# A change to a kernel

A Trainium2 kernel in raw Bass. Each change is traced through the code before it is run; then its result is given, and at the end why.

## The inputs

From the reference program:

~~~python
kernel_name = 'mk_conv_attn_hybrid_d2_conv_nchw128_r4_2dc75a'
~~~

The reference program's inputs, by name, type and shape:

~~~text
x: float32 [4, 32, 16, 16]
L0_conv_W_fc: float32 [32, 32]
L0_conv_b_fc: float32 [32]
L0_conv_gamma: float32 [32]
L0_conv_beta: float32 [32]
L1_ffn_sigma: float32 [16]
L1_ffn_phi: float32 [1024, 16]
L1_ffn_M_u: float32 [4, 3, 32, 32]
L1_ffn_M_phi_plus: float32 [4, 16, 32, 32]
L1_ffn_M_phi_minus: float32 [4, 16, 32, 32]
L1_ffn_log_weights: float32 [4]
L1_ffn_gumbel: float32 [4]
~~~

## The kernel

This version passes the check below. Parts that the changes do not touch are left out, as marked.

~~~python
from contextlib import ExitStack
import numpy as np
import concourse.bass as bass
from concourse import mybir
ALU = mybir.AluOpType
ACT = mybir.ActivationFunctionType
F32 = mybir.dt.float32
F16 = mybir.dt.float16
I32 = mybir.dt.int32
AX_X = mybir.AxisListType.X
B, C, T = 4, 32, 256
P = B * C
HT = T // 2
NX = 4
K = 16
NTAU = 3
PH = P // C
PA = P // C
NM = T // PH
NS = NM // PA
NG = 4
EG = C // NG
PAD = PH
BN_EPS = 1e-5
GN_EPS = 1e-5
LN_EPS = 1e-5
RADIUS2 = 16.0 ** 2
USCALE = 256.0
PTOP = 2.0 ** 15
TINY = 1e-15
IDENT, CENTER, SAME_C, REP_K = (n * P for n in range(4))
SIGN = 4 * P
COL32 = SIGN + 2
BMASK = COL32 + B
NCONST = BMASK + B * 6
P_BIAS, P_GAMMA, P_BETA, P_SIGMA, P_LOGW, P_GUMBEL = 0, 1, 2, 3, 4, 4 + NX
P_EXPERT = P_GUMBEL + NX
P_RANK = P_EXPERT + NX
P_LENS = P_RANK + NX
P_WT = P_LENS + NX
NSMALL = P_WT + P
WARM_START, WARM_SILU, WARM_STD, WARM_Z, WARM_XM, WARM_LAST, WARM_U = 10, 2, 2, 1, 1, 1, 2
def stu_hybrid_kernel(nc, x, consts, small, mfilt, phi, mu, out):
    with ExitStack() as ctx:
        def sb(name, shape, dt=F32):
            return ctx.enter_context(nc.sbuf_tensor(name, shape, dt))
        sems = {}
        def sem(name):
            if name not in sems:
                sems[name] = ctx.enter_context(nc.semaphore("s_" + name))
            return sems[name]
        bank = [ctx.enter_context(nc.psum_tensor(f"bank{i}", [P, 512], F32)) for i in range(4)]
        quad = ctx.enter_context(nc.psum_tensor("quad", [P, 4, 512], F32))
        chainA, chainB, gbank = bank[0], bank[1], (bank[2][:, :], bank[3][:, :])
        x_sb = sb("x_sb", [P, T])
        cst = sb("cst", [P, NCONST])
        ident16 = sb("ident16", [P, P], F16)
        sml = sb("sml", [P, NSMALL])
        m_sb = sb("m_sb", [P, C * C])
        junk = sb("junk", [P, C * C])
        phi_sb = sb("phi_sb", [P, T])
        phis = sb("phis", [P, T])
        mu_sb = sb("mu_sb", [P, NX, C])
        mumix = sb("mumix", [P, NX, C])
        mtap = sb("mtap", [P, C])
        neghalf = sb("neghalf", [P, P], F16)
        maskhalf = sb("maskhalf", [P, B], F16)
        hq = sb("hq", [P, 2, T], F16)
# ... lines 69 to 73 left out
        eps = sb("eps", [P, 4])
# ... lines 75 to 84 left out
        hsq = sb("hsq", [P, T])
        thr = sb("thr", [P, 2, B])
        hb = sb("hb", [P, T])
        hgraph = sb("hgraph", [P, B, 2, T])
        deg = sb("deg", [P, 2, B])
        rdeg = sb("rdeg", [P, 2, B])
        rdegc = sb("rdegc", [P, T])
        xe = sb("xe", [P, 2, P])
        edget = sb("edget", [P, 2, B, C])
        conv = sb("conv", [P, T])
        bnst = sb("bnst", [P, B, 6])
        y = sb("y", [P, T])
        th = sb("th", [P, T])
        silu = sb("silu", [P, T])
        x1 = sb("x1", [P, T])
        wo = sb("wo", [P, T])
        xm = sb("xm", [P, T])
# ... lines 102 to 115 left out
        res = sb("res", [P, T])
        ident = cst[:, IDENT:IDENT + P]
        logits, expl, soft, ranked, wts, onehot = (lg[:, n * NX:(n + 1) * NX] for n in range(6))
        (lmax, lsum, smax, ws, sig, sc_m, isc, p2_m, phimax, lrec, bnd, fmax, rowm, mul1, q1, bp, wsc, scm,
         length) = (tiny[:, n:n + 1] for n in range(19))
        mean, var, gstd, grstd = (st[:, n:n + 1] for n in range(4))
        bnaff = sb("bnaff", [P, 9])
        bstd, brstd, ba2, bb2, gamma2, beta2, nmean = (bnaff[:, n + 2:n + 3] for n in range(7))
        rs6 = sb("rs6", [P, 6])
        cs6 = sb("cs6", [P, 6])
        block = ctx.enter_context(nc.Block())
        mixbank = (gbank[0], chainB[:, :])
        gacc = tuple(acc.rearrange("p (s e a) -> p s e a", e=EG, a=PA)
                     for acc in (gbank[0], gbank[1], chainB[:, :], gbank[0]))
        backbank = (chainB, chainA)
        @block.sync
        def _(sp):
            sp.dma_start(x_sb[:, :], x).then_inc(sem("x_in"), 16)
            sp.dma_start(phi_sb[:, :], phi).then_inc(sem("phi_in"), 16)
            sp.dma_start(m_sb[:, :], mfilt).then_inc(sem("m_in"), 16)
            sp.dma_start(cst[:, :], consts).then_inc(sem("const_in"), 16)
            sp.dma_start(mu_sb[:, :, :], mu.rearrange("p (i f) -> p i f", i=NX)).then_inc(sem("mu_in"), 16)
            for half in range(2):
                t = slice(HT * half, HT * half + HT)
                sp.wait_ge(sem("res"), half + 1)
                sp.dma_start(out[:, t], res[:, t]).then_inc(sem("out"), 16)
            sp.wait_ge(sem("out"), 32)
        @block.gpsimd
        def _(pool):
            step = [0]
            def link(ins):
                step[0] += 1
                ins.then_inc(sem("pool_step"), 1)
                pool.wait_ge(sem("pool_step"), step[0])
            pool.memset(neghalf[:, :], -0.5).then_inc(sem("half"), 1)
            link(pool.memset(maskhalf[:, :], 0.0))
            for b in range(B):
                pool.memset(maskhalf[32 * b:32 * b + 32, b:b + 1], -0.5).then_inc(sem("half"), 1)
            pool.wait_ge(sem("half"), 1 + B)
            pool.memset(u2[:, :, 0:PAD], 0.0).then_inc(sem("zero"), 1)
            pool.memset(ones32[:, :], 1.0).then_inc(sem("ones"), 1)
            pool.iota(tpos[:, :], [[1, T]], base=0, channel_multiplier=0,
                      allow_small_or_imprecise_dtypes=True).then_inc(sem("tpos"), 1)
            pool.wait_ge(sem("small_in"), 16)
            pool.wait_ge(sem("h"), 1)
            pool.tensor_scalar(hb[:, :], h[:, :], sml[:, P_BIAS:P_BIAS + 1], 0.0, ALU.add, ALU.add)\
                .then_inc(sem("hb"), 1)
            pool.wait_ge(sem("phi_in"), 16)
            pool.wait_ge(sem("const_in"), 16)
            pool.tensor_tensor(phis[:, :].rearrange("p (m s) -> p m s", s=2),
                               phi_sb[:, :].rearrange("p (m s) -> p m s", s=2),
                               cst[:, SIGN:SIGN + 2].unsqueeze(1).broadcast_to([P, HT, 2]), ALU.mult)\
                .then_inc(sem("phis"), 1)
            pool.wait_ge(sem("mu_in"), 16)
            pool.wait_ge(sem("wts"), 1)
            link(pool.tensor_tensor(mumix[:, :, :], mu_sb[:, :, :], wts.unsqueeze(2).broadcast_to([P, NX, C]),
                                    ALU.mult))
            link(pool.tensor_tensor(mumix[:, 0:2, :], mumix[:, 0:2, :], mumix[:, 2:4, :], ALU.add))
            pool.tensor_tensor(mtap[:, :], mumix[:, 0, :], mumix[:, 1, :], ALU.add).then_inc(sem("mtap"), 1)
            pool.wait_ge(sem("rowm"), 2)
            pool.wait_ge(sem("scale_m"), 2)
            link(pool.tensor_scalar(mtap[:, :], mtap[:, :], scm, 0.0, ALU.mult, ALU.add))
            pool.wait_ge(sem("tpos"), 1)
            pool.wait_ge(sem("length"), 1)
            pool.tensor_scalar(maskp[:, :], tpos[:, :], length, isc, ALU.is_lt, ALU.mult).then_inc(sem("mask"), 1)
            for q in range(NG):
# ... lines 182 to 184 left out
            link(pool.tensor_scalar(gh[:, 0, :, 0], g0[:, :], 1.0, 0.0, ALU.mult, ALU.add))
            pool.tensor_tensor(gl[:, 0, :, 0], g0[:, :], gh[:, 0, :, 0], ALU.subtract).then_inc(sem("g_ready"), 1)
        @block.scalar
        def _(act):
            act.dma_start(sml[:, 0:P_WT], small[:, 0:P_WT]).then_inc(sem("small_in"), 16)
            act.dma_start(sml[:, P_WT:NSMALL], small[:, P_WT:NSMALL]).then_inc(sem("weight_in"), 16)
            loads = []
            def tables(func):
                loads.append(func)
                act.activation(spare[:, len(loads) - 1:len(loads)], eps[:, 0:1], func)
            def g_high(q):
                act.wait_ge(sem(f"g_psum{q}"), PH)
                act.activation(gh[:, :, EG * q:EG * q + EG, :], gacc[q], ACT.Copy).then_inc(sem(f"g_high{q}"), 1)
            act.wait_ge(sem("eps"), 1)
            tables(ACT.Sqrt)
            act.wait_ge(sem("gn_mv"), 1)
            act.activation(gstd, var, ACT.Sqrt, bias=eps[:, 0:1]).then_inc(sem("gn_std"), 1)
            act.wait_ge(sem("small_in"), 16)
            act.activation(sig, sml[:, P_SIGMA:P_SIGMA + 1], ACT.Sqrt).then_inc(sem("sig"), 1)
            act.wait_ge(sem("sig"), 1)
            act.activation(sig, sig, ACT.Sqrt).then_inc(sem("sig"), 1)
            tables(ACT.Exp)
            act.wait_ge(sem("logits"), 1)
            act.activation(expl, ranked, ACT.Exp, accum_out=lsum).then_inc(sem("expl"), 1)
            act.wait_ge(sem("m_in"), 16)
            act.activation(junk[:, :], m_sb[:, :], ACT.Abs, accum_out=rowm).then_inc(sem("rowm"), 1)
            act.wait_ge(sem("xe_psum"), 1)
            act.activation(xe[:, :, :], gbank[1][:, 0:2 * P].rearrange("p (h f) -> p h f", h=2), ACT.Copy)\
               .then_inc(sem("xe"), 1)
            act.wait_ge(sem("mtap"), 1)
            act.wait_ge(sem("rowm"), 1)
            act.activation(junk[:, 0:C], mtap[:, :], ACT.Abs, accum_out=mul1).then_inc(sem("rowm"), 1)
            tables(ACT.Sqrt)
            act.wait_ge(sem("const_in"), 16)
            act.activation(ident16[:, :], ident, ACT.Copy).then_inc(sem("ident16"), 1)
            act.wait_ge(sem("rdegc_psum"), B)
            act.activation(rdegc[:, :], gbank[1][:, 0:T], ACT.Copy).then_inc(sem("rdegc"), 1)
            for n in range(2):
                act.wait_ge(sem("mix_psum"), n + 1)
                act.activation(mst[:, 16 * n:16 * n + 16, :], mixbank[n].rearrange("p (e d) -> p e d", d=C),
                               ACT.Copy).then_inc(sem("mst"), 1)
            act.wait_ge(sem("bn_mv"), 1)
            act.activation(bstd, bnaff[:, 1:2], ACT.Sqrt, bias=eps[:, 1:2]).then_inc(sem("bn_std"), 1)
            tables(ACT.Exp)
            act.wait_ge(sem("halves"), 1)
            act.activation(th[:, :], conv[:, :], ACT.Tanh, scale=ba2, bias=bb2).then_inc(sem("th"), 1)
            tables(ACT.Sqrt)
            act.wait_ge(sem("xm_psum"), 1)
            act.activation(sq[:, :], quad[:, 0, 0:T], ACT.Square).then_inc(sem("sq"), 1)
            act.wait_ge(sem("var_psum"), 1)
            act.activation(std[:, :], chainA[:, T:T + 2 * B], ACT.Sqrt, bias=eps[:, 2:3]).then_inc(sem("std"), 1)
            tables(ACT.Exp)
            g_high(0)
            g_high(1)
            for n in range(2):
                for b in range(B):
                    act.wait_ge(sem(f"scores{b}"), 2)
                    act.activation(e_sb[:, b, n, :], quad[:, b, n * T:(n + 1) * T], ACT.Exp,
                                   accum_out=den[:, n, b:b + 1]).then_inc(sem("exp"), 1)
            tables(ACT.Sqrt)
            act.wait_ge(sem("av"), B)
            act.activation(o_sb[:, :], chainA[:, 0:T], ACT.Copy).then_inc(sem("o"), 1)
            act.wait_ge(sem("xm_psum"), 2)
            act.activation(sq[:, :], quad[:, 0, 0:T], ACT.Square).then_inc(sem("sq"), 1)
            act.wait_ge(sem("var_psum"), 2)
            act.activation(std[:, :], chainA[:, T:T + 2 * B], ACT.Sqrt, bias=eps[:, 3:4], scale=USCALE ** -2)\
# ... lines 251 to 253 left out
            for half in range(2):
                t = slice(HT * half, HT * half + HT)
                act.activation(v2[:, 0, 0:2, t], quad[:, 0:2, t], ACT.Copy).then_inc(sem("v_act"), 1)
            for b in range(2):
                act.wait_ge(sem(f"v_psum{b}"), 2 * PH)
# ... lines 259 to 261 left out
        def _(pe):
            def keep_busy(dst, count):
                for _ in range(count):
                    pe.matmul(dst, busy[:, 0:1].broadcast_to([P, P]), busy[:, 0:1].broadcast_to([P, 512]),
                              start=True, stop=True)
            def turn(dst, src, signal):
                for n in range(2):
                    mm = pe.transpose(dst[:, n * P:(n + 1) * P], src[:, n * P:(n + 1) * P], ident)
                mm.then_inc(sem(signal), 1)
            def turn_rows(dst, rows, signal, halves=(0, 1)):
                for n in halves:
                    for b in range(B):
                        mm = pe.matmul(dst[32 * b:32 * b + 32, n * P:(n + 1) * P],
                                       rows[:, n * B + b:n * B + b + 1].broadcast_to([P, C]), ident,
                                       start=True, stop=True)
                        if n == halves[-1]:
                            mm.then_inc(sem(signal), 1)
            def taps(pair):
                for e in range(EG):
                    for n in pair:
                        r = slice(32 * n, 32 * n + 32)
                        for q in range(PH):
                            mm = pe.matmul(gacc[n][32 * q:32 * q + 32, :, e, :],
                                           mst[r, EG * n + e, :], phis[r, q:T:PH], start=True, stop=True)
                            if e == EG - 1:
                                mm.then_inc(sem(f"g_psum{n}"), 1)
            def mix(n):
                pe.matmul(mixbank[n], rw[:, :], m_sb[:, 512 * n:512 * n + 512], start=True, stop=True)\
                  .then_inc(sem("mix_psum"), 1)
# ... lines 291 to 298 left out
            pe.wait_ge(sem("half"), 1 + B)
            pe.wait_ge(sem("hsq_high"), 1)
            pe.wait_ge(sem("hsq_low"), 1)
            for n in range(2):
                for part in range(2):
                    mm = pe.matmul(gbank[0][:, n * B:(n + 1) * B], hq[:, part, n * HT:(n + 1) * HT],
                                   maskhalf[:, :], start=(part == 0), stop=(part == 1))
            mm.then_inc(sem("sqi_psum"), 1)
            for b in range(B):
                r = slice(32 * b, 32 * b + 32)
                for part in range(2):
                    mm = pe.matmul(quad[:, b, :], neghalf[r, :],
                                   hq[r, part, :].unsqueeze(1).broadcast_to([32, 2, T]),
                                   start=False, stop=(part == 1), skip_group_check=True)
                mm.then_inc(sem(f"gram{b}"), 1)
            pe.wait_ge(sem("weight_in"), 16)
            for n in range(2):
                mm = pe.matmul(gbank[1][:, n * P:(n + 1) * P], h[:, n * HT:(n + 1) * HT], sml[:, P_WT:P_WT + P],
                               start=True, stop=True)
            mm.then_inc(sem("xe_psum"), 1)
            pe.wait_ge(sem("xe"), 1)
            for b in range(B):
                for n in range(2):
                    pe.wait_ge(sem("compare"), 2 * b + n + 1)
                    for half in range(2):
                        mm = pe.matmul(chainA[:, half * P + 32 * b:half * P + 32 * b + 32],
                                       hgraph[:, b, n, half * HT:half * HT + HT], xe[:, n, 32 * b:32 * b + 32],
                                       start=(n == 0 and half == 0), stop=(n == 1), skip_group_check=True)
            mm.then_inc(sem("edge_psum"), 1)
            pe.wait_ge(sem("const_in"), 16)
            pe.wait_ge(sem("rdeg"), 1)
            turn_rows(gbank[1], rdeg[:, :, :].rearrange("p h b -> p (h b)"), "rdegc_psum")
            pe.wait_ge(sem("ones"), 1)
            pe.wait_ge(sem("bp"), 1)
            pe.matmul(gbank[0][:, 2 * B:2 * B + 1], ones32[:, :], bp, start=True, stop=True)\
              .then_inc(sem("bound_psum"), 1)
            pe.wait_ge(sem("edget"), 1)
            for n in range(2):
                for b in range(B):
                    mm = pe.matmul(quad[32 * b:32 * b + 32, 0, 0:T], edget[:, n, b, :], hgraph[:, b, n, :],
                                   start=(n == 0), stop=(n == 1))
                    if n == 1:
                        mm.then_inc(sem("vert_psum"), 1)
            pe.wait_ge(sem("m_in"), 16)
            pe.wait_ge(sem("rw"), 1)
            mix(0)
            mix(1)
            pe.wait_ge(sem("bnst"), 1)
            pe.matmul(chainA[:, 0:B * 6], cst[:, SAME_C:SAME_C + P], bnst[:, :, :].rearrange("p b s -> p (b s)"),
                      start=True, stop=True).then_inc(sem("bn_psum"), 1)
            pe.wait_ge(sem("phis"), 1)
            pe.wait_ge(sem("mst"), 1)
# ... lines 351 to 356 left out
            pe.matmul(quad[:, 0, 0:T], cst[:, CENTER:CENTER + P], silu[:, :], start=False, stop=True)\
              .then_inc(sem("xm_psum"), 1)
            def variance(n_th):
                pe.wait_ge(sem("sq"), n_th)
                for n in range(2):
                    mm = pe.matmul(chainA[:, T + n * B:T + (n + 1) * B], sq[:, n * P:(n + 1) * P],
                                   cst[:, COL32:COL32 + B], start=True, stop=True)
                mm.then_inc(sem("var_psum"), 1)
            keep_busy(quad[:, 2, :], WARM_XM)
            variance(1)
# ... lines 367 to 371 left out
            for b in range(B):
                r = slice(32 * b, 32 * b + 32)
                for n in range(2):
                    pe.matmul(quad[:, b, n * T:(n + 1) * T], z[r, n * HT:(n + 1) * HT], z[r, :],
                              start=True, stop=True).then_inc(sem(f"scores{b}"), 1)
            turn(chainA[:, T:2 * T], z, "zt_psum")
            pe.wait_ge(sem("mst"), 2)
# ... lines 379 to 381 left out
            for n in range(2):
                for b in range(B):
# ... lines 384 to 386 left out
                    if n == 1:
                        mm.then_inc(sem("av"), 1)
                if n == 0:
                    pe.wait_ge(sem("g_low1"), 1)
                    keep_busy(gbank[1], WARM_LAST)
                    pe.wait_ge(sem("rden"), 1)
                    turn_rows(gbank[1], rden[:, :, :].rearrange("p h b -> p (h b)"), "rden_psum0", (0,))
            pe.wait_ge(sem("rden"), 2)
            turn_rows(gbank[1], rden[:, :, :].rearrange("p h b -> p (h b)"), "rden_psum1", (1,))
            pe.wait_ge(sem("x1"), 1)
            pe.matmul(quad[:, 0, 0:T], cst[:, CENTER:CENTER + P], x1[:, :], start=True, stop=False)
            keep_busy(quad[:, 2, :], WARM_U)
            pe.wait_ge(sem("wo"), 1)
            pe.matmul(quad[:, 0, 0:T], cst[:, CENTER:CENTER + P], wo[:, :], start=False, stop=True)\
              .then_inc(sem("xm_psum"), 1)
            keep_busy(quad[:, 2, :], WARM_XM)
            variance(2)
            keep_busy(quad[:, 2, :], WARM_STD)
            pe.wait_ge(sem("rstd"), 2)
            turn_rows(chainA, rstd, "rstdc_psum")
            keep_busy(quad[:, 2, :], WARM_Z)
            def to_phases(part, b, dst):
                for q in range(PH):
                    pe.matmul(dst[32 * q:32 * q + 32, :], ident16[:, 32 * b:32 * b + 32],
                              u2[:, part, PAD - q:PAD - q + T], start=True, stop=True).then_inc(sem(f"v_psum{b}"), 1)
            def convolve(half, g, part, steps, first=False, last=False):
                acc = gbank[half].rearrange("p (b t) -> p b t", b=B)
                for s in steps:
                    begin = HT * half - PH * PA * s
                    lag = max(0, -begin)
                    mm = pe.matmul(acc[:, :, lag:HT], g[:, s, :, :].rearrange("p e a -> p (e a)"),
                                   v2[:, part, :, begin + lag:begin + HT],
                                   start=(first and s == steps[0]), stop=(last and s == steps[-1]),
                                   skip_group_check=True)
                if last:
                    mm.then_inc(sem("stu_psum"), 1)
            def steps(half, zero_last=False):
                order = list(range(NS // 2 * (half + 1)))
                return order[1:] + order[:1] if zero_last else order
# ... lines 426 to 463 left out
        def _(dve):
            step = [0]
            def mark(ins):
                step[0] += 1
                ins.then_inc(sem("dve_step"), 1)
            def settle():
                dve.wait_ge(sem("dve_step"), step[0])
            def link(ins):
                mark(ins)
                settle()
            def g_high(q):
                dve.wait_ge(sem(f"g_psum{q}"), PH)
                dve.tensor_copy(gh[:, :, EG * q:EG * q + EG, :], gacc[q])\
                   .then_inc(sem(f"g_high{q}"), 1)
            def g_low(q):
                part = slice(EG * q, EG * q + EG)
                dve.wait_ge(sem(f"g_high{q}"), 1)
                dve.tensor_tensor(gl[:, :, part, :], gacc[q], gh[:, :, part, :], ALU.subtract)\
                   .then_inc(sem(f"g_low{q}"), 1)
            dve.memset(busy[:, :], 1.0).then_inc(sem("busy"), 1)
            for n, v in enumerate((GN_EPS, BN_EPS, LN_EPS, LN_EPS * USCALE ** -2)):
                ins = dve.memset(eps[:, n:n + 1], v)
            ins.then_inc(sem("eps"), 1)
            dve.wait_ge(sem("x_in"), 16)
            link(dve.bn_stats(rs6[:, :], x_sb[:, :]))
# ... lines 489 to 491 left out
            dve.wait_ge(sem("gn_std"), 1)
            mark(dve.reciprocal(grstd, gstd))
            settle()
            dve.tensor_scalar(h[:, :], x_sb[:, :], mean, grstd, ALU.subtract, ALU.mult).then_inc(sem("h"), 1)
            mark(dve.reduce_max(lmax, logits, AX_X))
            dve.wait_ge(sem("h"), 1)
            dve.tensor_tensor(hsq[:, :], h[:, :], h[:, :], ALU.mult).then_inc(sem("hsq"), 1)
            settle()
            dve.tensor_scalar(ranked, logits, lmax, None, ALU.subtract).then_inc(sem("logits"), 1)
            dve.wait_ge(sem("hsq"), 1)
            dve.tensor_copy(hq[:, 0, :], hsq[:, :]).then_inc(sem("hsq_high"), 1)
            dve.wait_ge(sem("hsq_high"), 1)
            dve.tensor_tensor(hq[:, 1, :], hsq[:, :], hq[:, 0, :], ALU.subtract).then_inc(sem("hsq_low"), 1)
            dve.wait_ge(sem("phi_in"), 16)
            mark(dve.tensor_reduce(phimax, phi_sb[:, :], AX_X, ALU.max, apply_absolute_value=True))
            dve.wait_ge(sem("expl"), 1)
            link(dve.reciprocal(lrec, lsum))
            link(dve.tensor_scalar(soft, expl, lrec, None, ALU.mult))
            link(dve.reduce_max(smax, soft, AX_X))
            link(dve.scalar_tensor_tensor(out=ranked, in0=soft, scalar=smax, in1=sml[:, P_RANK:P_RANK + NX],
                                          op0=ALU.is_equal, op1=ALU.mult))
            link(dve.reduce_max(fmax, ranked, AX_X))
            def compare(b, n):
                dve.wait_ge(sem(f"gram{b}"), 1)
                dve.tensor_scalar(hgraph[:, b, n, :], quad[:, b, n * T:(n + 1) * T], thr[:, n, b:b + 1],
                                  0.0, ALU.is_gt, ALU.add, accum_out=deg[:, n, b:b + 1]).then_inc(sem("compare"), 1)
            dve.wait_ge(sem("sqi_psum"), 1)
            dve.tensor_scalar(thr[:, :, :].rearrange("p h b -> p (h b)"), gbank[0][:, 0:2 * B], -1.0, -RADIUS2 / 2,
                              ALU.mult, ALU.add).then_inc(sem("thr"), 1)
            dve.wait_ge(sem("thr"), 1)
            settle()
            mark(dve.scalar_tensor_tensor(out=wts, in0=ranked, scalar=fmax, in1=soft,
                                          op0=ALU.is_equal, op1=ALU.subtract))
            compare(0, 0)
            settle()
            dve.tensor_tensor(wts, wts, soft, ALU.add).then_inc(sem("wts"), 1)
            compare(0, 1)
            dve.wait_ge(sem("wts"), 1)
            dve.wait_ge(sem("sig"), 2)
            mark(dve.scalar_tensor_tensor(out=wsum[:, 0, :], in0=wts, scalar=sig, in1=sml[:, P_EXPERT:P_EXPERT + NX],
                                          op0=ALU.mult, op1=ALU.mult, accum_out=ws))
            compare(1, 0)
            settle()
            mark(dve.tensor_tensor(q1, ws, phimax, ALU.mult))
            compare(1, 1)
            compare(2, 0)
            compare(2, 1)
            settle()
            dve.wait_ge(sem("rowm"), 2)
            dve.scalar_tensor_tensor(out=bp, in0=rowm, scalar=q1, in1=mul1, op0=ALU.mult, op1=ALU.add)\
               .then_inc(sem("bp"), 1)
            compare(3, 0)
            compare(3, 1)
            dve.wait_ge(sem("compare"), 2 * B)
            dve.reciprocal(rdeg[:, :, :], deg[:, :, :]).then_inc(sem("rdeg"), 1)
            mark(dve.tensor_scalar(onehot, ranked, fmax, None, ALU.is_equal))
            dve.wait_ge(sem("rdeg"), 1)
            dve.wait_ge(sem("edge_psum"), 1)
            dve.tensor_tensor(edget[:, :, :, :], chainA[:, 0:T].rearrange("p (h b c) -> p h b c", h=2, b=B),
                              rdeg[:, :, :].unsqueeze(3).broadcast_to([P, 2, B, C]), ALU.mult)\
               .then_inc(sem("edget"), 1)
            dve.wait_ge(sem("bound_psum"), 1)
            link(dve.tensor_scalar(bnd, gbank[0][:, 2 * B:2 * B + 1], TINY, None, ALU.max))
            link(dve.tensor_scalar(p2_m.bitcast(I32), bnd.bitcast(I32), 0x7F800000, None, ALU.bitwise_and))
            link(dve.reciprocal(sc_m, p2_m))
            link(dve.scalar_tensor_tensor(out=wsc, in0=sc_m, scalar=PTOP / 2, in1=ws, op0=ALU.mult, op1=ALU.mult))
            dve.wait_ge(sem("const_in"), 16)
            dve.tensor_scalar(rw[:, :], cst[:, REP_K:REP_K + P], wsc, None, ALU.mult).then_inc(sem("rw"), 1)
            dve.wait_ge(sem("vert_psum"), B)
            dve.wait_ge(sem("rdegc"), 1)
            dve.tensor_tensor(conv[:, :], quad[:, 0, 0:T], rdegc[:, :], ALU.mult).then_inc(sem("vert"), 1)
            dve.wait_ge(sem("vert"), 1)
            dve.wait_ge(sem("hb"), 1)
            link(dve.tensor_tensor(conv[:, :], conv[:, :], hb[:, :], ALU.add))
            link(dve.bn_stats(cs6[:, :], conv[:, :]))
            dve.tensor_tensor(bnst[:, :, :], cst[:, BMASK:BMASK + B * 6].rearrange("p (b s) -> p b s", b=B),
                              cs6[:, :].unsqueeze(1).broadcast_to([P, B, 6]), ALU.mult).then_inc(sem("bnst"), 1)
            mark(dve.tensor_scalar(gamma2, sml[:, P_GAMMA:P_GAMMA + 1], 0.5, None, ALU.mult))
            mark(dve.tensor_scalar(beta2, sml[:, P_BETA:P_BETA + 1], 0.5, None, ALU.mult))
            dve.scalar_tensor_tensor(out=wsum[:, 1, :], in0=onehot, scalar=1.0, in1=sml[:, P_LENS:P_LENS + NX],
                                     op0=ALU.mult, op1=ALU.mult, accum_out=length).then_inc(sem("length"), 1)
            dve.wait_ge(sem("bn_psum"), 1)
            dve.bn_aggr(bnaff[:, 0:2], chainA[:, 0:B * 6]).then_inc(sem("bn_mv"), 1)
            dve.wait_ge(sem("bn_mv"), 1)
            mark(dve.tensor_scalar(nmean, bnaff[:, 0:1], -1.0, None, ALU.mult))
            dve.wait_ge(sem("bn_std"), 1)
            link(dve.reciprocal(brstd, bstd))
            link(dve.tensor_tensor(ba2, brstd, gamma2, ALU.mult))
            dve.scalar_tensor_tensor(out=bb2, in0=ba2, scalar=nmean, in1=beta2, op0=ALU.mult, op1=ALU.add)\
               .then_inc(sem("halves"), 1)
            dve.wait_ge(sem("halves"), 1)
            dve.tensor_scalar(y[:, :], conv[:, :], ba2, bb2, ALU.mult, ALU.add).then_inc(sem("y"), 1)
            dve.tensor_scalar(isc, p2_m, 2.0 / PTOP / USCALE, None, ALU.mult).then_inc(sem("scale_m"), 1)
            dve.tensor_scalar(scm, sc_m, PTOP / 2, None, ALU.mult).then_inc(sem("scale_m"), 1)
            dve.wait_ge(sem("y"), 1)
            dve.wait_ge(sem("th"), 1)
            dve.scalar_tensor_tensor(out=silu[:, :], in0=th[:, :], scalar=1.0, in1=y[:, :],
                                     op0=ALU.add, op1=ALU.mult).then_inc(sem("silu"), 1)
            dve.wait_ge(sem("silu"), 1)
            dve.tensor_tensor(x1[:, :], silu[:, :], x_sb[:, :], ALU.add).then_inc(sem("x1"), 1)
            dve.wait_ge(sem("sq"), 1)
            dve.tensor_copy(xm[:, :], quad[:, 0, 0:T]).then_inc(sem("xm"), 1)
            dve.wait_ge(sem("std"), 1)
            dve.reciprocal(rstd[:, :], std[:, :]).then_inc(sem("rstd"), 1)
            dve.wait_ge(sem("xm"), 1)
            dve.wait_ge(sem("rstdc_psum"), B)
            dve.tensor_tensor(z[:, :], xm[:, :], chainA[:, 0:T], ALU.mult).then_inc(sem("z"), 1)
            g_low(0)
            dve.wait_ge(sem("zt_psum"), 1)
            dve.tensor_copy(zt[:, :, :, :].rearrange("p h b c -> p (h b c)"), chainA[:, T:2 * T]).then_inc(sem("zt"), 1)
            g_low(1)
            dve.wait_ge(sem("exp"), B)
            dve.reciprocal(rden[:, 0, :], den[:, 0, :]).then_inc(sem("rden"), 1)
            g_high(2)
            dve.wait_ge(sem("exp"), 2 * B)
            dve.reciprocal(rden[:, 1, :], den[:, 1, :]).then_inc(sem("rden"), 1)
            g_low(2)
            dve.wait_ge(sem("o"), 1)
            dve.wait_ge(sem("rden_psum0"), B)
            dve.wait_ge(sem("rden_psum1"), B)
            dve.tensor_tensor(wo[:, :], gbank[1][:, 0:T], o_sb[:, :], ALU.mult).then_inc(sem("wo"), 1)
            dve.wait_ge(sem("wo"), 1)
            dve.tensor_tensor(t2[:, :], wo[:, :], x1[:, :], ALU.add).then_inc(sem("t2"), 1)
            g_high(3)
            dve.wait_ge(sem("sq"), 2)
# ... lines 617 to 665 left out
def kernel(x, L0_conv_W_fc, L0_conv_b_fc, L0_conv_gamma, L0_conv_beta, L1_ffn_sigma, L1_ffn_phi, L1_ffn_M_u,
# ... lines 667 to 673 left out
    small[:, P_BIAS] = np.tile(as_np(L0_conv_b_fc), B)
    small[:, P_GAMMA] = np.tile(as_np(L0_conv_gamma), B)
    small[:, P_BETA] = np.tile(as_np(L0_conv_beta), B)
    small[:, P_SIGMA] = np.tile(as_np(L1_ffn_sigma), P // K)
# ... lines 678 to 683 left out
    phi4 = np.tile(as_np(L1_ffn_phi)[:T].T, (P // K, 1))
# ... lines 685 to 696 left out
    aps = [nc.dram_tensor(n, a.shape, mybir.dt.from_np(a.dtype), kind="ExternalInput").ap() for n, a in ins.items()]
    out = nc.dram_tensor("out", (P, T), F32, kind="ExternalOutput").ap()
# ... lines 699 to 702 left out
~~~

## The check

Each version is built for the chip and then run in the instruction-level simulator with its race detector on. The run must end, and the outputs must be finite and agree with the reference within bounds. A version can fail by a data race, a semaphore race, a deadlock, NaN or inf, wrong values, a read of memory that it has not written, or a refusal by the build. The simulator fills memory that was never written with NaN and refuses most reads of bytes that still belong to an earlier tile.

## Change 1, to the kernel above

~~~diff
--- before.py
+++ after.py
@@ -39,7 +39,7 @@
 P_LENS = P_RANK + NX
 P_WT = P_LENS + NX
 NSMALL = P_WT + P
-WARM_START, WARM_SILU, WARM_STD, WARM_Z, WARM_XM, WARM_LAST, WARM_U = 10, 2, 2, 1, 1, 1, 2
+WARM_START, WARM_SILU, WARM_STD, WARM_Z, WARM_XM, WARM_LAST = 10, 2, 2, 1, 1, 1
 def stu_hybrid_kernel(nc, x, consts, small, mfilt, phi, mu, out):
     with ExitStack() as ctx:
         def sb(name, shape, dt=F32):
@@ -90,8 +90,10 @@
         rdeg = sb("rdeg", [P, 2, B])
         rdegc = sb("rdegc", [P, T])
         xe = sb("xe", [P, 2, P])
+        edgec = sb("edgec", [P, T])
         edget = sb("edget", [P, 2, B, C])
         conv = sb("conv", [P, T])
+        cm = sb("cm", [P, T])
         bnst = sb("bnst", [P, B, 6])
         y = sb("y", [P, T])
         th = sb("th", [P, T])
@@ -119,12 +121,14 @@
         (lmax, lsum, smax, ws, sig, sc_m, isc, p2_m, phimax, lrec, bnd, fmax, rowm, mul1, q1, bp, wsc, scm,
          length) = (tiny[:, n:n + 1] for n in range(19))
         mean, var, gstd, grstd = (st[:, n:n + 1] for n in range(4))
-        bnaff = sb("bnaff", [P, 9])
-        bstd, brstd, ba2, bb2, gamma2, beta2, nmean = (bnaff[:, n + 2:n + 3] for n in range(7))
+        bnaff = sb("bnaff", [P, 7])
+        bvar, brstd, ba2, gamma2, beta2 = (bnaff[:, n + 2:n + 3] for n in range(5))
+        power = sb("power", [P, 1])
         rs6 = sb("rs6", [P, 6])
         cs6 = sb("cs6", [P, 6])
         block = ctx.enter_context(nc.Block())
         mixbank = (gbank[0], chainB[:, :])
+        edgebank = chainB[:, 0:T].rearrange("p (h b c) -> p h b c", h=2, b=B)
         gacc = tuple(acc.rearrange("p (s e a) -> p s e a", e=EG, a=PA)
                      for acc in (gbank[0], gbank[1], chainB[:, :], gbank[0]))
         backbank = (chainB, chainA)
@@ -156,6 +160,7 @@
             pool.memset(ones32[:, :], 1.0).then_inc(sem("ones"), 1)
             pool.iota(tpos[:, :], [[1, T]], base=0, channel_multiplier=0,
                       allow_small_or_imprecise_dtypes=True).then_inc(sem("tpos"), 1)
+            pool.memset(power[:, :], -0.5).then_inc(sem("power"), 1)
             pool.wait_ge(sem("small_in"), 16)
             pool.wait_ge(sem("h"), 1)
             pool.tensor_scalar(hb[:, :], h[:, :], sml[:, P_BIAS:P_BIAS + 1], 0.0, ALU.add, ALU.add)\
@@ -171,8 +176,10 @@
             link(pool.tensor_tensor(mumix[:, :, :], mu_sb[:, :, :], wts.unsqueeze(2).broadcast_to([P, NX, C]),
                                     ALU.mult))
             link(pool.tensor_tensor(mumix[:, 0:2, :], mumix[:, 0:2, :], mumix[:, 2:4, :], ALU.add))
-            pool.tensor_tensor(mtap[:, :], mumix[:, 0, :], mumix[:, 1, :], ALU.add).then_inc(sem("mtap"), 1)
-            pool.wait_ge(sem("rowm"), 2)
+            link(pool.tensor_tensor(mtap[:, :], mumix[:, 0, :], mumix[:, 1, :], ALU.add))
+            pool.wait_ge(sem("bn_var"), 1)
+            pool.wait_ge(sem("power"), 1)
+            pool.tensor_tensor(brstd, bvar, power[:, :], ALU.pow).then_inc(sem("bn_rstd"), 1)
             pool.wait_ge(sem("scale_m"), 2)
             link(pool.tensor_scalar(mtap[:, :], mtap[:, :], scm, 0.0, ALU.mult, ALU.add))
             pool.wait_ge(sem("tpos"), 1)
@@ -199,35 +206,43 @@
             tables(ACT.Sqrt)
             act.wait_ge(sem("gn_mv"), 1)
             act.activation(gstd, var, ACT.Sqrt, bias=eps[:, 0:1]).then_inc(sem("gn_std"), 1)
+            act.wait_ge(sem("h"), 1)
+            act.activation(hq[:, 0, :], h[:, :], ACT.Square).then_inc(sem("hsq_high"), 1)
+            act.activation(hsq[:, :], h[:, :], ACT.Square).then_inc(sem("hsq"), 1)
             act.wait_ge(sem("small_in"), 16)
             act.activation(sig, sml[:, P_SIGMA:P_SIGMA + 1], ACT.Sqrt).then_inc(sem("sig"), 1)
             act.wait_ge(sem("sig"), 1)
             act.activation(sig, sig, ACT.Sqrt).then_inc(sem("sig"), 1)
-            tables(ACT.Exp)
             act.wait_ge(sem("logits"), 1)
             act.activation(expl, ranked, ACT.Exp, accum_out=lsum).then_inc(sem("expl"), 1)
-            act.wait_ge(sem("m_in"), 16)
-            act.activation(junk[:, :], m_sb[:, :], ACT.Abs, accum_out=rowm).then_inc(sem("rowm"), 1)
             act.wait_ge(sem("xe_psum"), 1)
             act.activation(xe[:, :, :], gbank[1][:, 0:2 * P].rearrange("p (h f) -> p h f", h=2), ACT.Copy)\
                .then_inc(sem("xe"), 1)
-            act.wait_ge(sem("mtap"), 1)
+            act.wait_ge(sem("m_in"), 16)
+            act.activation(junk[:, :], m_sb[:, :], ACT.Abs, accum_out=rowm).then_inc(sem("rowm"), 1)
+            def edge_rows(b):
+                r = slice(32 * b, 32 * b + 32)
+                act.wait_ge(sem("edge_psum"), b + 1)
+                act.activation(edgec[r, :], chainA[r, 0:T], ACT.Copy).then_inc(sem("edgec"), 1)
+            edge_rows(0)
+            act.wait_ge(sem("mu_in"), 16)
             act.wait_ge(sem("rowm"), 1)
-            act.activation(junk[:, 0:C], mtap[:, :], ACT.Abs, accum_out=mul1).then_inc(sem("rowm"), 1)
-            tables(ACT.Sqrt)
+            act.activation(junk[:, 0:NX * C], mu_sb[:, :, :].rearrange("p i f -> p (i f)"), ACT.Abs, accum_out=mul1)\
+               .then_inc(sem("rowm"), 1)
+            edge_rows(1)
             act.wait_ge(sem("const_in"), 16)
             act.activation(ident16[:, :], ident, ACT.Copy).then_inc(sem("ident16"), 1)
+            edge_rows(2)
+            edge_rows(3)
             act.wait_ge(sem("rdegc_psum"), B)
             act.activation(rdegc[:, :], gbank[1][:, 0:T], ACT.Copy).then_inc(sem("rdegc"), 1)
             for n in range(2):
                 act.wait_ge(sem("mix_psum"), n + 1)
                 act.activation(mst[:, 16 * n:16 * n + 16, :], mixbank[n].rearrange("p (e d) -> p e d", d=C),
                                ACT.Copy).then_inc(sem("mst"), 1)
-            act.wait_ge(sem("bn_mv"), 1)
-            act.activation(bstd, bnaff[:, 1:2], ACT.Sqrt, bias=eps[:, 1:2]).then_inc(sem("bn_std"), 1)
-            tables(ACT.Exp)
             act.wait_ge(sem("halves"), 1)
-            act.activation(th[:, :], conv[:, :], ACT.Tanh, scale=ba2, bias=bb2).then_inc(sem("th"), 1)
+            act.wait_ge(sem("cm"), 1)
+            act.activation(th[:, :], cm[:, :], ACT.Tanh, scale=ba2, bias=beta2).then_inc(sem("th"), 1)
             tables(ACT.Sqrt)
             act.wait_ge(sem("xm_psum"), 1)
             act.activation(sq[:, :], quad[:, 0, 0:T], ACT.Square).then_inc(sem("sq"), 1)
@@ -316,23 +331,39 @@
                 mm = pe.matmul(gbank[1][:, n * P:(n + 1) * P], h[:, n * HT:(n + 1) * HT], sml[:, P_WT:P_WT + P],
                                start=True, stop=True)
             mm.then_inc(sem("xe_psum"), 1)
+            def edge_sums(b, n):
+                pe.wait_ge(sem("compare"), 2 * b + n + 1)
+                mm = pe.matmul(chainA[32 * b:32 * b + 32, 0:T], xe[:, n, 32 * b:32 * b + 32], hgraph[:, b, n, :],
+                               start=(n == 0), stop=(n == 1))
+                if n == 1:
+                    mm.then_inc(sem("edge_psum"), 1)
+            def turn_edges(b, dst):
+                r = slice(32 * b, 32 * b + 32)
+                pe.wait_ge(sem("edgec"), b + 1)
+                if b:
+                    pe.wait_ge(sem("edget_psum"), b)
+                for n in range(2):
+                    mm = pe.matmul(dst[:, n, :], edgec[r, n * P:(n + 1) * P],
+                                   cst[r, IDENT + 32 * b:IDENT + 32 * b + 32], start=True, stop=True)
+                mm.then_inc(sem("edget_psum"), 1)
             pe.wait_ge(sem("xe"), 1)
-            for b in range(B):
-                for n in range(2):
-                    pe.wait_ge(sem("compare"), 2 * b + n + 1)
-                    for half in range(2):
-                        mm = pe.matmul(chainA[:, half * P + 32 * b:half * P + 32 * b + 32],
-                                       hgraph[:, b, n, half * HT:half * HT + HT], xe[:, n, 32 * b:32 * b + 32],
-                                       start=(n == 0 and half == 0), stop=(n == 1), skip_group_check=True)
-            mm.then_inc(sem("edge_psum"), 1)
             pe.wait_ge(sem("const_in"), 16)
+            edge_sums(0, 0)
+            edge_sums(0, 1)
+            edge_sums(1, 0)
+            for b in range(1, B):
+                edge_sums(b, 1)
+                turn_edges(b - 1, edgebank[:, :, b - 1, :])
+                if b < B - 1:
+                    edge_sums(b + 1, 0)
             pe.wait_ge(sem("rdeg"), 1)
             turn_rows(gbank[1], rdeg[:, :, :].rearrange("p h b -> p (h b)"), "rdegc_psum")
+            turn_edges(B - 1, quad[:, 1, 0:2 * C].rearrange("p (h c) -> p h c", h=2))
             pe.wait_ge(sem("ones"), 1)
             pe.wait_ge(sem("bp"), 1)
             pe.matmul(gbank[0][:, 2 * B:2 * B + 1], ones32[:, :], bp, start=True, stop=True)\
               .then_inc(sem("bound_psum"), 1)
-            pe.wait_ge(sem("edget"), 1)
+            pe.wait_ge(sem("edget"), 2)
             for n in range(2):
                 for b in range(B):
                     mm = pe.matmul(quad[32 * b:32 * b + 32, 0, 0:T], edget[:, n, b, :], hgraph[:, b, n, :],
@@ -395,7 +426,6 @@
             turn_rows(gbank[1], rden[:, :, :].rearrange("p h b -> p (h b)"), "rden_psum1", (1,))
             pe.wait_ge(sem("x1"), 1)
             pe.matmul(quad[:, 0, 0:T], cst[:, CENTER:CENTER + P], x1[:, :], start=True, stop=False)
-            keep_busy(quad[:, 2, :], WARM_U)
             pe.wait_ge(sem("wo"), 1)
             pe.matmul(quad[:, 0, 0:T], cst[:, CENTER:CENTER + P], wo[:, :], start=False, stop=True)\
               .then_inc(sem("xm_psum"), 1)
@@ -495,61 +525,69 @@
             dve.tensor_scalar(h[:, :], x_sb[:, :], mean, grstd, ALU.subtract, ALU.mult).then_inc(sem("h"), 1)
             mark(dve.reduce_max(lmax, logits, AX_X))
             dve.wait_ge(sem("h"), 1)
-            dve.tensor_tensor(hsq[:, :], h[:, :], h[:, :], ALU.mult).then_inc(sem("hsq"), 1)
             settle()
             dve.tensor_scalar(ranked, logits, lmax, None, ALU.subtract).then_inc(sem("logits"), 1)
             dve.wait_ge(sem("hsq"), 1)
-            dve.tensor_copy(hq[:, 0, :], hsq[:, :]).then_inc(sem("hsq_high"), 1)
             dve.wait_ge(sem("hsq_high"), 1)
             dve.tensor_tensor(hq[:, 1, :], hsq[:, :], hq[:, 0, :], ALU.subtract).then_inc(sem("hsq_low"), 1)
             dve.wait_ge(sem("phi_in"), 16)
             mark(dve.tensor_reduce(phimax, phi_sb[:, :], AX_X, ALU.max, apply_absolute_value=True))
-            dve.wait_ge(sem("expl"), 1)
-            link(dve.reciprocal(lrec, lsum))
-            link(dve.tensor_scalar(soft, expl, lrec, None, ALU.mult))
-            link(dve.reduce_max(smax, soft, AX_X))
-            link(dve.scalar_tensor_tensor(out=ranked, in0=soft, scalar=smax, in1=sml[:, P_RANK:P_RANK + NX],
-                                          op0=ALU.is_equal, op1=ALU.mult))
-            link(dve.reduce_max(fmax, ranked, AX_X))
+            dve.wait_ge(sem("sqi_psum"), 1)
+            dve.tensor_scalar(thr[:, :, :].rearrange("p h b -> p (h b)"), gbank[0][:, 0:2 * B], -1.0, -RADIUS2 / 2,
+                              ALU.mult, ALU.add).then_inc(sem("thr"), 1)
             def compare(b, n):
                 dve.wait_ge(sem(f"gram{b}"), 1)
                 dve.tensor_scalar(hgraph[:, b, n, :], quad[:, b, n * T:(n + 1) * T], thr[:, n, b:b + 1],
                                   0.0, ALU.is_gt, ALU.add, accum_out=deg[:, n, b:b + 1]).then_inc(sem("compare"), 1)
-            dve.wait_ge(sem("sqi_psum"), 1)
-            dve.tensor_scalar(thr[:, :, :].rearrange("p h b -> p (h b)"), gbank[0][:, 0:2 * B], -1.0, -RADIUS2 / 2,
-                              ALU.mult, ALU.add).then_inc(sem("thr"), 1)
+            def edges_scaled(first, last, turned):
+                dve.tensor_tensor(edget[:, :, first:last, :], turned,
+                                  rdeg[:, :, first:last].unsqueeze(3).broadcast_to([P, 2, last - first, C]), ALU.mult)\
+                   .then_inc(sem("edget"), 1)
             dve.wait_ge(sem("thr"), 1)
+            compare(0, 0)
+            dve.wait_ge(sem("expl"), 1)
+            mark(dve.reciprocal(lrec, lsum))
+            compare(0, 1)
+            settle()
+            mark(dve.tensor_scalar(soft, expl, lrec, None, ALU.mult))
+            compare(1, 0)
+            settle()
+            mark(dve.reduce_max(smax, soft, AX_X))
+            compare(1, 1)
+            settle()
+            mark(dve.scalar_tensor_tensor(out=ranked, in0=soft, scalar=smax, in1=sml[:, P_RANK:P_RANK + NX],
+                                          op0=ALU.is_equal, op1=ALU.mult))
+            compare(2, 0)
+            settle()
+            mark(dve.reduce_max(fmax, ranked, AX_X))
+            compare(2, 1)
             settle()
             mark(dve.scalar_tensor_tensor(out=wts, in0=ranked, scalar=fmax, in1=soft,
                                           op0=ALU.is_equal, op1=ALU.subtract))
-            compare(0, 0)
+            compare(3, 0)
             settle()
             dve.tensor_tensor(wts, wts, soft, ALU.add).then_inc(sem("wts"), 1)
-            compare(0, 1)
+            compare(3, 1)
             dve.wait_ge(sem("wts"), 1)
             dve.wait_ge(sem("sig"), 2)
             mark(dve.scalar_tensor_tensor(out=wsum[:, 0, :], in0=wts, scalar=sig, in1=sml[:, P_EXPERT:P_EXPERT + NX],
                                           op0=ALU.mult, op1=ALU.mult, accum_out=ws))
-            compare(1, 0)
+            dve.wait_ge(sem("compare"), 2 * B)
+            dve.reciprocal(rdeg[:, :, :], deg[:, :, :]).then_inc(sem("rdeg"), 1)
             settle()
             mark(dve.tensor_tensor(q1, ws, phimax, ALU.mult))
-            compare(1, 1)
-            compare(2, 0)
-            compare(2, 1)
+            dve.wait_ge(sem("rdeg"), 1)
+            dve.wait_ge(sem("edget_psum"), B - 1)
+            edges_scaled(0, B - 1, edgebank[:, :, 0:B - 1, :])
             settle()
             dve.wait_ge(sem("rowm"), 2)
             dve.scalar_tensor_tensor(out=bp, in0=rowm, scalar=q1, in1=mul1, op0=ALU.mult, op1=ALU.add)\
                .then_inc(sem("bp"), 1)
-            compare(3, 0)
-            compare(3, 1)
-            dve.wait_ge(sem("compare"), 2 * B)
-            dve.reciprocal(rdeg[:, :, :], deg[:, :, :]).then_inc(sem("rdeg"), 1)
             mark(dve.tensor_scalar(onehot, ranked, fmax, None, ALU.is_equal))
-            dve.wait_ge(sem("rdeg"), 1)
-            dve.wait_ge(sem("edge_psum"), 1)
-            dve.tensor_tensor(edget[:, :, :, :], chainA[:, 0:T].rearrange("p (h b c) -> p h b c", h=2, b=B),
-                              rdeg[:, :, :].unsqueeze(3).broadcast_to([P, 2, B, C]), ALU.mult)\
-               .then_inc(sem("edget"), 1)
+            mark(dve.tensor_scalar(gamma2, sml[:, P_GAMMA:P_GAMMA + 1], 0.5, None, ALU.mult))
+            mark(dve.tensor_scalar(beta2, sml[:, P_BETA:P_BETA + 1], 0.5, None, ALU.mult))
+            dve.wait_ge(sem("edget_psum"), B)
+            edges_scaled(B - 1, B, quad[:, 1, 0:2 * C].rearrange("p (h b c) -> p h b c", h=2, b=1))
             dve.wait_ge(sem("bound_psum"), 1)
             link(dve.tensor_scalar(bnd, gbank[0][:, 2 * B:2 * B + 1], TINY, None, ALU.max))
             link(dve.tensor_scalar(p2_m.bitcast(I32), bnd.bitcast(I32), 0x7F800000, None, ALU.bitwise_and))
@@ -566,21 +604,19 @@
             link(dve.bn_stats(cs6[:, :], conv[:, :]))
             dve.tensor_tensor(bnst[:, :, :], cst[:, BMASK:BMASK + B * 6].rearrange("p (b s) -> p b s", b=B),
                               cs6[:, :].unsqueeze(1).broadcast_to([P, B, 6]), ALU.mult).then_inc(sem("bnst"), 1)
-            mark(dve.tensor_scalar(gamma2, sml[:, P_GAMMA:P_GAMMA + 1], 0.5, None, ALU.mult))
-            mark(dve.tensor_scalar(beta2, sml[:, P_BETA:P_BETA + 1], 0.5, None, ALU.mult))
             dve.scalar_tensor_tensor(out=wsum[:, 1, :], in0=onehot, scalar=1.0, in1=sml[:, P_LENS:P_LENS + NX],
                                      op0=ALU.mult, op1=ALU.mult, accum_out=length).then_inc(sem("length"), 1)
             dve.wait_ge(sem("bn_psum"), 1)
             dve.bn_aggr(bnaff[:, 0:2], chainA[:, 0:B * 6]).then_inc(sem("bn_mv"), 1)
             dve.wait_ge(sem("bn_mv"), 1)
-            mark(dve.tensor_scalar(nmean, bnaff[:, 0:1], -1.0, None, ALU.mult))
-            dve.wait_ge(sem("bn_std"), 1)
-            link(dve.reciprocal(brstd, bstd))
-            link(dve.tensor_tensor(ba2, brstd, gamma2, ALU.mult))
-            dve.scalar_tensor_tensor(out=bb2, in0=ba2, scalar=nmean, in1=beta2, op0=ALU.mult, op1=ALU.add)\
-               .then_inc(sem("halves"), 1)
+            dve.tensor_scalar(bvar, bnaff[:, 1:2], BN_EPS, None, ALU.add).then_inc(sem("bn_var"), 1)
+            dve.tensor_scalar(cm[:, :], conv[:, :], bnaff[:, 0:1], None, ALU.subtract).then_inc(sem("cm"), 1)
+            dve.wait_ge(sem("bn_rstd"), 1)
+            settle()
+            dve.tensor_tensor(ba2, brstd, gamma2, ALU.mult).then_inc(sem("halves"), 1)
             dve.wait_ge(sem("halves"), 1)
-            dve.tensor_scalar(y[:, :], conv[:, :], ba2, bb2, ALU.mult, ALU.add).then_inc(sem("y"), 1)
+            dve.wait_ge(sem("cm"), 1)
+            dve.tensor_scalar(y[:, :], cm[:, :], ba2, beta2, ALU.mult, ALU.add).then_inc(sem("y"), 1)
             dve.tensor_scalar(isc, p2_m, 2.0 / PTOP / USCALE, None, ALU.mult).then_inc(sem("scale_m"), 1)
             dve.tensor_scalar(scm, sc_m, PTOP / 2, None, ALU.mult).then_inc(sem("scale_m"), 1)
             dve.wait_ge(sem("y"), 1)
~~~

### Trace

1. Hunks in order.
- Constants: `WARM_U` removed.
- Buffers: `edgec`, `cm` [128,256] f32 and `power` [128,1] added; `bnaff` 9 to 7 columns; `edgebank` = chainB columns 0:256.
- Pool: `power` memset; `mtap` sum linked, semaphore `mtap` gone; wait `rowm` gone; `brstd = bvar pow power`, semaphores `bn_var`, `power`, `bn_rstd`.
- ACT: both squares (`hq[:,0]`, `hsq`); three `tables` calls gone; `edge_rows(b)`; `mul1` from `mu_sb`; BN sqrt gone; tanh reads `cm`.
- PE: `edge_sums`, `turn_edges` into chainB and quad bank 1; `edget` wait 2; a `keep_busy` gone.
- DVE: compares interleaved with the softmax chain; `edges_scaled` twice; `gamma2`, `beta2` earlier; BN affine through `cm`.

2. Names. `range(5)` gives bvar=2, brstd=3, ba2=4, gamma2=5, beta2=6, within 7 columns; `bn_aggr` writes 0:2. The printed uses of `bstd`, `bb2`, `nmean`, `WARM_U` and waits on `mtap` and `bn_std` are all removed. Left-out lines are not judged. Three fewer `tables` calls use fewer columns of `spare`. On SBUF, growth is about 2 KiB per partition. These names close.

3. Squares. ACT waits `h`≥1, writes `hq[:,0,:]` (`hsq_high`) and `hsq` (`hsq`). DVE waits both before `hq[:,1] = hsq - hq[:,0]`. PE waits `hsq_high` and `hsq_low`. If ACT rounded the fp16 part differently, the subtraction would absorb it, since it uses the stored `hq[:,0]`. Can ACT be stuck before it? It needs only `gn_mv` and `h`; `h` needs `gn_std`, incremented just above. Closed.

4. DVE chain. `thr` reads gbank[0] after `sqi_psum`; PE next writes gbank[0] at the bound matmul, which waits `bp`, later on DVE. compare(0,0), wait `expl`, mark `lrec`; compare(0,1); settle; mark `soft`; compare(1,0); settle; `smax`; compare(1,1); settle; `ranked`; compare(2,0); settle; `fmax`; compare(2,1); settle; `wts` first half; compare(3,0); settle; second half incrementing `wts`. Each consumer has a settle after its producer's mark. `ranked` is overwritten after ACT read it, because `expl` was waited. `ws` is marked, settle precedes `q1`, settle precedes `bp`. `onehot` reads `ranked` and `fmax`, settled before. Each compare waits its own `gram{b}`; counts at PE are 2b+n+1 in the same order (0,0),(0,1)...(3,1). Closed.

5. Edge matmul. Output chainA[32b:32b+32, 0:256]; stationary `xe[:, n, 32b:+32]` K=128, M=32; moving `hgraph[:, b, n, :]` 128x256. This is the transpose of the old product, one group per quadrant. Issue order: (0,0),(0,1),(1,0); b=1: (1,1), turn 0, (2,0); b=2: (2,1), turn 1, (3,0); b=3: (3,1), turn 2. Do open groups destroy each other? Only different b overlap, and the Trainium skill's PSUM page says `first_mm` clears the bank only on the quadrants written. Within one b, n=0 starts and n=1 stops with nothing else in that quadrant between. Closed.

6. `edge_rows(b)` on ACT reads chainA rows 32b..32b+31 after `edge_psum`≥b+1. Meanwhile PE may write rows of b+1 in the same bank: for example, ACT on rows 0-31 while edge_sums(1,0) writes 32-63. Is that a bank conflict? The same skill page measured the same bank on different quadrants as clean, bytes are disjoint, and no later edge_sums touches a quadrant that ACT still reads. By the hardware rule it is legal; a checker that goes by whole bank would object, but nothing printed says so.

7. `turn_edges(b)`: stationary `edgec[r, n*128:+128]` (32 rows), moving identity block (32 rows, same r), output [128,32]; result element (t,c) equals edgec(c,t), so `dst[:, n, :]` carries half n. The two row ranges start together at 32b. Different row tiles write chainB for b=0,1,2: may two be in flight? The page forbids it; `pe.wait_ge(sem("edget_psum"), b)` holds turn b until turn b-1 is complete. Both n of one b use one row tile. `cst` is covered by `const_in`, now waited earlier. Closed.

8. turn 3 writes quad[:,1,0:64]. Its former data, gram 1, is read by compare(1,0) and (1,1); PE has waited `compare`≥8 by edge_sums(3,1). The gram row tile finished before those compares. Vert writes quad bank 0 only, after `edget`≥2, so DVE's read of bank 1 precedes all later writes. `mix(1)` into chainB likewise follows `edget`≥2, which covers edges_scaled(0,3). chainA's next printed write, `bn_psum`, follows edgec 4. Closed.

9. `edges_scaled(0,3)`: edget[:, :, 0:3, :], edgebank [:, :, 0:3, :], rdeg broadcast [128,2,3,32]; after `edget_psum`≥3. The second takes 3:4 with b=1 view, after ≥4. Together they fill all four b. `rdeg` is waited. One PSUM tensor input each. Closed.

10. Deadlock. ACT: `xe`, rowm, edge_rows(0), mu_in, mul1, edge_rows(1), ident16, edge_rows(2), edge_rows(3), rdegc. PE turn 0 needs edgec 1, which needs edge_psum 1: already issued. turn 1 needs edgec 2, with edge_psum 2 issued just before. turn 2 needs edge_psum 3, also before. `rdeg` needs compares, `wts`, `sig`: none depends on later PE work. turn 3 needs edgec 4, from edge_psum 4. PE's `bp` wait comes after turn 3; DVE's `bp` needs edget_psum 3 and rowm 2; DVE's edget_psum 4 needs only turn 3. No cycle.

11. `rowm` counts: ACT waits `rowm`≥1 before rewriting junk[:,0:128], so the second increment is ordered; `mu_in` covers `mu_sb`. `mul1` is now the sum of |mu| over all 4x32 entries, an upper bound of the mixed |mtap| when weights are at most 1. The weights are selected softmax values. The bound only sets a power-of-two scale, compensated by `isc` and `scm`/`wsc`; a larger bound costs a few bits of the high/low fp16 pair. Overflow cannot follow. Small accuracy cost only.

12. Pool. `mtap` lost its ACT reader, so dropping `rowm` before its rewrite leaves no unordered access. `brstd` waits `bn_var`, incremented by the DVE write of `bvar`, and `power`. DVE waits `bn_rstd` before `ba2`. DVE does not need Pool's earlier work beyond `wts` and `mu_in`, both met; `scale_m` is waited only after the pow. All operands are [128,1] f32 in SBUF, as Pool requires. Is `ALU.pow` allowed in a Pool tensor_tensor? The Trainium skill does not say; this is a residual doubt. bvar = var + 1e-5 is positive, so no NaN.

13. BN affine. cm = conv - mean; ba2 = rstd*gamma/2; argument ba2*cm + beta/2 equals the old one. `settle()` covers `gamma2`, `beta2`; ACT waits `halves` and `cm`; DVE waits both before `y`. `gamma2` and `beta2` read `sml` after `expl`, and ACT waited `small_in` before `expl`. Closed.

14. The removed `keep_busy(quad[:, 2, :], WARM_U)` wrote only scratch bank 2; the open group in bank 0 is unaffected. Table preloads are hints: the skill's ScalarE page says a load is put before every activation that needs one.

15. No definite fault was found. The riskiest access is chainA being read by ACT in one quadrant while PE writes another; `act.wait_ge(sem("edge_psum"), b + 1)` and quadrant separation close it. Next are the pow on Pool (a build refusal if disallowed) and a bank-wide conflict check. The forecast is a pass.

Verdict before the run: it passes the check (chance of passing: 80 in 100).

### Result

The version passed the check. It also gave the right result on a Trainium2 chip.

## Why change 1 passed

A near version failed with a data race:

~~~text
PsumBankConflict: PSUM bank conflict (core 0): PE WRITE(bank1) and the earlier PE WRITE(bank1) both use PSUM bank 1, partitions 0-31, and nothing orders them: the earlier instruction is PE instruction #38 and engine PE is only synchronized with PE instructions through #36. PSUM collision: two Tensor Engine matmuls from different row tiles (stationary operands at SBUF partitions 0 and 32, tiling mode 32x128) write the same PSUM bank quadrant (partitions 0-127 and 0-127) without ordering. The PE array runs different row tiles of one tiling mode concurrently; on trn2 this is NRT error 1004 (PSUM_COLLISION) at 4 or more fp32 columns per matmul and silently wrong sums at 1-2 columns.
[cut]
~~~

From that version to this one:

~~~diff
--- before.py
+++ after.py
@@ -341,4 +341,6 @@
                 r = slice(32 * b, 32 * b + 32)
                 pe.wait_ge(sem("edgec"), b + 1)
+                if b:
+                    pe.wait_ge(sem("edget_psum"), b)
                 for n in range(2):
                     mm = pe.matmul(dst[:, n, :], edgec[r, n * P:(n + 1) * P],
~~~

The rule comes from the Trainium skill's PSUM page, and the near version's message repeats it: two matmuls from different row tiles of one tiling mode may not write one PSUM bank quadrant unordered.

`turn_edges(b, ...)` takes 32 stationary rows from `edgec[r, ...]`, with r starting at 32b, and its output covers 128 partitions. Calls 0, 1 and 2 all write `edgebank`, which is chainB, the message's bank 1. Calls 0 and 1 therefore use row tiles 0 and 32 on the same four quadrants.

`pe.wait_ge(sem("edgec"), b + 1)` does not order them. For b=1 it needs the copy after `edge_psum` 2, and edge_sums(1, 1), which raises that count, is issued before turn 0.

The near version lacks only `if b: pe.wait_ge(sem("edget_psum"), b)`. Its message names stationary partitions 0 and 32, mode 32x128, with PE synchronized through #36 while the earlier write is #38. Likely #36 is that edge_sums(1, 1) matmul and #38 the last of turn 0. With the line, turn b starts only after all b earlier turns have completed. Turn 3 writes quad bank 1 instead.

The passing version also gave the right result on the chip; the near version on a chip is not run.

The trace in hindsight. Step 7 decided it, closing the row-tile risk with the exact line that the near version lacks.

- Step 3, "It needs only `gn_mv` and `h`": ACT also waits `eps` before these.
- Step 5, "Only different b overlap": no two edge groups are ever open at once, because PE issues n=0 and n=1 of each b back to back.
- Step 10, "with edge_psum 2 issued just before": edge_sums(1, 1) is issued before turn 0; the one just before turn 1 is edge_sums(2, 1).
- Step 11, "The weights are selected softmax values": `wts` is the one-hot comparison minus `soft`, plus `soft`, so about 0 or 1. The bound on `mul1` still holds.
- Step 12, "DVE does not need Pool's earlier work beyond `wts` and `mu_in`": DVE waits Pool's `hb`, and `wts` is DVE's own signal.
- Step 15 ranks chainA's quadrant sharing as riskiest; the near version broke on chainB.

The pass and chip run settle Pool's `ALU.pow` being accepted. The whole-bank checker doubt of step 6 drew no objection. Step 11's overflow claim follows from the code: `sc_m` is the reciprocal of the bound's power of two, so a larger bound only shrinks the scaled values.

To carry over. When K=32 matmuls of one tiling mode with stationary rows at different partition starts write one PSUM bank quadrant, check that a wait on the earlier matmul's completion or an explicit drain precedes the later one; a wait on its input is not enough when, as here, that wait covers only PE work issued before the earlier matmul.
